# A change to a kernel

A Trainium2 kernel in raw Bass. Each change is traced through the code before it is run; then its result is given, and at the end why.

## The inputs

From the reference program:

~~~python
kernel_name = 'mk_vit_tower_cls_d1_tok_img256_3e24b0'
~~~

The reference program's inputs, by name, type and shape:

~~~text
x: float32 [32, 256, 64, 64]
cls_tok: float32 [1, 1, 256]
L0_tok_ln_q_w: float32 [256]
L0_tok_ln_q_b: float32 [256]
L0_tok_Wq: float32 [256, 256]
L0_tok_ln_kv_w: float32 [256]
L0_tok_ln_kv_b: float32 [256]
L0_tok_Wkv: float32 [512, 256]
L0_tok_proj_w: float32 [256, 256]
L0_tok_proj_b: float32 [256]
L0_attn_W_ih: float32 [256, 256]
L0_attn_W_hh: float32 [256, 256]
L0_attn_b_ih: float32 [256]
L0_attn_b_hh: float32 [256]
L0_ffn_router_w: float32 [8, 256]
L0_ffn_w1: float32 [8, 256, 256]
L0_ffn_b1: float32 [8, 256]
L0_ffn_w2: float32 [8, 256, 256]
L0_ffn_b2: float32 [8, 256]
~~~

## The kernel

This version passes the check below. Parts that the changes do not touch are left out, as marked.

~~~python
from contextlib import ExitStack
import concourse.bass as bass
from concourse import mybir
P = 128
F32 = mybir.dt.float32
F16 = mybir.dt.float16
ALU = mybir.AluOpType
ACT = mybir.ActivationFunctionType
X = mybir.AxisListType.X
B, C, IMG, STRIDE = 32, 256, 64, 4
HEADS, E = 8, 8
NPIX = STRIDE * STRIDE
D = C // HEADS
CC = C // P
TOKS = (IMG // STRIDE) ** 2
UNITS = B * TOKS // P
HALVES = TOKS // P
GP = P // NPIX
G = P // GP
PIX = P * NPIX
XBUF = 4
PT = 64
WSC = 64.0
EPS = 1e-5
TPC = 4
CHUNKS = UNITS // TPC
class Turn:
    width = 1
    def __init__(self, j, k):
        self.j, self.k = j, k
        self.two = k % 2
    def count(self, per, plus):
        return self.j * (self.width * per) + (self.k * per + plus)
class Unit(Turn):
    width = XBUF
    def __init__(self, j, k):
        super().__init__(j, k)
        self.x = k % XBUF
    def before(self, n=1):
        return Unit(self.j, self.k - n)
class Chunk(Turn):
    width = 2
    def __init__(self, j, k, last=False):
        super().__init__(j, k)
        self.last = last
        self.tiles = 1 if last else TPC
        self.rows = B if last else P
        self.cols = self.tiles * self.rows
        self.fills = (self.tiles + 1) // 2
    def next(self):
        return Chunk(self.j, self.k + 1, isinstance(self.j, int) and self.j * 2 + self.k + 1 == CHUNKS)
def wait(eng, sem, unit, per, plus):
    v = unit.count(per, plus)
    if isinstance(v, int) and v <= 0:
        return
    eng.wait_ge(sem, v)
def wait_all(eng, waits):
    values = [(sem, unit.count(per, plus)) for sem, unit, per, plus in waits]
    for _, v in values:
        eng.compute_val(v)
    for sem, v in values:
        if not isinstance(v, int) or v > 0:
            eng.wait_ge(sem, v)
def over_slots(eng, slot, spare=0):
    last = UNITS // XBUF - 1
    for k in range(XBUF):
        slot(eng, Unit(0, k), True, k >= 1, k >= 2, k >= 3)
    with eng.Fori(0, last - spare) as j:
        for k in range(XBUF, 2 * XBUF):
            slot(eng, Unit(j, k), True, True, True, True)
    for n in range(spare):
        for k in range(XBUF, 2 * XBUF):
            slot(eng, Unit(last - spare + n, k), True, True, True, True)
    for k in range(3):
        slot(eng, Unit(last, XBUF + k), False, k < 1, k < 2, True)
def vit_tower(nc, xg, cls_tok, ln_q_w, ln_q_b, wqT, ln_kv_w, ln_kv_w_col, ln_kv_b, wk, wvT, projT, proj_b,
              wihT, whhT, b_ih, b_hh, routerT, w1, b1, w2, b2, ident_in, mask_in, iota_in, out):
    h2_dram = nc.dram_tensor("h2_dram", [UNITS, P, C], F32, kind="Internal").ap()
    ctx = ExitStack()
    with ctx:
        def sb(name, shape, dt=F32):
            return ctx.enter_context(nc.sbuf_tensor(name, shape, dt))
        def sem(name):
            return ctx.enter_context(nc.semaphore(name))
        ident = sb("ident", [P, P])
# ... lines 86 to 101 left out
        ih_s = sb("ih_s", [P, CC, C])
        hh_s = sb("hh_s", [P, CC, C])
# ... lines 104 to 112 left out
        def sa(name, shape, dt=F32):
            return stage_a.enter_context(nc.sbuf_tensor(name, shape, dt))
# ... lines 115 to 131 left out
        sc2 = sa("sc2", [P, G, HEADS])
# ... lines 133 to 162 left out
        xnT = sa("xnT", [P, CC, P + 1])
        hT = [sa(f"hT{i}", [P, CC, P + 1]) for i in range(2)]
        h2 = sa("h2", [P, C])
        pbank = [ctx.enter_context(nc.psum_tensor(f"bank{i}", [P, 512], F32)) for i in range(8)]
        TX, US, ZB, MI = pbank[0:2], pbank[2:4], pbank[4:6], pbank[6:8]
# ... lines 168 to 188 left out
        NCONST = 17
# ... lines 190 to 211 left out
        def load_x(sp, u, ahead):
            n = u.j * XBUF + (u.k + ahead)
            n = n if isinstance(n, int) else sp.snap(n, min_val=0, max_val=UNITS - 1)
            t = Unit(u.j, u.k + ahead - XBUF)
            if not (isinstance(t.j, int) and t.j * XBUF + t.k < 0):
                wait_all(sp, [(s["xT_ps"], t, 8, 8), (s["s_ps"], t, 2, 2), (s["r_done"], t, 1, 1)])
            k = (u.k + ahead) % XBUF
            sp.dma_start(x_s[k][:, :, :], xg[n]).then_inc(x_in[k], 16)
        def wait_x(eng, u):
            eng.wait_ge(x_in[u.x], u.j * 16 + (u.k // XBUF + 1) * 16)
        @block.sync
        def _(sp):
            sp.dma_start(x_s[0][:, :, :], xg[0]).then_inc(x_in[0], 16)
            sync_prep(sp)
            sp.dma_start(x_s[3][:, :, :], xg[3]).then_inc(x_in[3], 16)
            sp.wait_ge(s["w_ready_dve"], 1)
            sp.wait_ge(s["w_ready_act"], 1)
            for n in (1, 2):
                sp.dma_start(x_s[n][:, :, :], xg[n]).then_inc(x_in[n], 16)
            def slot(sp, u, front, mid, back, end):
                v, z = u.before(), u.before(3)
                if mid:
                    t = v.j * XBUF + v.k
                    if not isinstance(t, int) or t + XBUF < UNITS:
                        load_x(sp, v, XBUF)
                if end:
                    n = z.j * XBUF + z.k
                    n = n if isinstance(n, int) else sp.snap(n, min_val=0, max_val=UNITS - 1)
                    wait_all(sp, [(s["h2_done"], z, 1, 1)])
                    sp.dma_start(h2_dram[n], h2[:, :]).then_inc(s["h2_out"], 16)
            over_slots(sp, slot, 1)
            sp.wait_ge(s["h2_out"], 16 * UNITS)
        @block.gpsimd
        def _(pool):
# ... lines 246 to 248 left out
            for i in range(2):
                pool.memset(hT[i][:, :, :], 0.0).then_inc(s["avg_set"], 1)
            pool.memset(xnT[:, :, :], 0.0).then_inc(s["avg_set"], 1)
            pool.wait_ge(s["avg_set"], 6)
            pool.wait_ge(s["cls_dve"], 3)
            pool.tensor_tensor(crs, cve, half_neg[0:B, 0:1], ALU.pow).then_inc(s["cls_pool"], 1)
            STEPS = CC * P // PT
            def pooling(pool, u, c, q, q0):
                xv = x_s[u.x][:, c, :].rearrange("p (t n) -> p t n", n=NPIX)[:, q * PT:(q + 1) * PT, :]
                base = 3 * q0
                pool.tensor_tensor(add8[:, :, :], xv[:, :, 0:8], xv[:, :, 8:16], ALU.add).then_inc(s["pool_adds"], 1)
                wait(pool, s["pool_adds"], u, 3 * STEPS, base + 1)
                pool.tensor_tensor(add4[:, :, :], add8[:, :, 0:4], add8[:, :, 4:8], ALU.add).then_inc(s["pool_adds"], 1)
                wait(pool, s["pool_adds"], u, 3 * STEPS, base + 2)
                pool.tensor_tensor(add2[:, :, :], add4[:, :, 0:2], add4[:, :, 2:4], ALU.add).then_inc(s["pool_adds"], 1)
                wait(pool, s["pool_adds"], u, 3 * STEPS, base + 3)
                i = pool.tensor_tensor(r_s[u.two][:, c, q * PT:(q + 1) * PT], add2[:, :, 0], add2[:, :, 1], ALU.add)
                if q0 == STEPS - 1:
                    i.then_inc(s["r_done"], 1)
            def pool_part(pool, u, parts):
                for n in parts:
                    if n == 0:
                        wait_x(pool, u)
                        wait(pool, s["q_ps"], u, 1, -1)
                    pooling(pool, u, n // (P // PT), n % (P // PT), n)
            pool_part(pool, Unit(0, 0), range(STEPS))
            def slot(pool, u, front, mid, back, end):
                v, w, z = u.before(), u.before(2), u.before(3)
                nxt = Unit(u.j, u.k + 1)
                more = front and not (isinstance(u.j, int) and u.j * XBUF + u.k + 1 >= UNITS)
                if mid:
                    wait(pool, s["px_var"], v, 3, 3)
                    pool.tensor_tensor(rs_px[v.two][:, :], v_e[:, :], half_neg[:, :], ALU.pow).then_inc(s["rs_px_done"], 1)
                if front:
                    wait(pool, s["q_var"], u, 1, 1)
                    pool.tensor_tensor(qve[:, :], qmv[:, 1:2], eps_c[:, :], ALU.add).then_inc(s["qve_done"], 1)
                    wait(pool, s["qve_done"], u, 1, 1)
                    pool.tensor_tensor(q_rs[:, :], qve[:, :], half_neg[:, 0:1], ALU.pow).then_inc(s["q_rs_done"], 1)
                if back:
                    wait(pool, s["pc_split"], w, 2, 2)
                    for part, dst in ((pch, pdh), (pcl, pdl)):
                        pool.tensor_tensor(dst[:, :, :, :].rearrange("p g h t -> p (g h) t"),
                                           part[:, :, :].rearrange("p g h -> p (g h)").unsqueeze(2).to_broadcast([P, G * HEADS, GP]),
                                           mask16[:, :].unsqueeze(1).to_broadcast([P, G * HEADS, GP]),
                                           ALU.mult).then_inc(s["pd_done"], 1)
                if front:
                    wait(pool, s["rT_done"], u, 1, 1)
                    if isinstance(u.j, int) and u.j * XBUF + u.k == 0:
                        pool.wait_ge(s["w_ready_dve"], 1)
                    wait(pool, s["h_done"], u, 1, -3)
                    pool.tensor_tensor(rc[u.x][:, :], rT[:, :], cvec[:, :], ALU.add).then_inc(s["rc_done"], 1)
                if end:
                    wait(pool, s["h_var"], z, 1, 1)
                    pool.tensor_tensor(hve[:, :], hmv[:, 1:2], eps_c[:, :], ALU.add).then_inc(s["hve_done"], 1)
                    wait(pool, s["hve_done"], z, 1, 1)
                    pool.tensor_tensor(h_rs[:, :], hve[:, :], half_neg[:, 0:1], ALU.pow).then_inc(s["h_rs_done"], 1)
                if more:
                    pool_part(pool, nxt, range(STEPS))
                if end and z.two == 0:
                    wait(pool, s["hT_done"], z, 2, 2)
                    b = z.j * HALVES + z.k // HALVES
                    pool.tensor_copy(clsH[:, :, bass.ds(b, 1)], hT[0][:, :, P:P + 1]).then_inc(s["clsH_done"], 1)
            over_slots(pool, slot, 1)
        @block.scalar
        def _(act):
# ... lines 314 to 317 left out
            act.wait_ge(s["prep_pe"], 3)
            act.activation(vb_col, MI[0][:, 0:CC], ACT.Copy).then_inc(s["prep_act"], 1)
            act.wait_ge(s["cls_pe"], 1)
            act.activation(xnT[:, :, P:P + 1], MI[1][:, 0:CC * B].rearrange("p (c b) -> p c b", b=B)[:, :, 0:1],
                           ACT.Copy).then_inc(s["w_ready_act"], 1)
            def x_out(act, u, fills):
                for f in fills:
                    wait(act, s["xT_ps"], u, 8, f + 1)
                    act.activation(xTh[u.x][:, 2 * f:2 * f + 2, :],
                                   TX[f % 2][:, :].rearrange("p (g c) -> p g c", c=C), ACT.Copy).then_inc(s["xT_done"], 1)
            def z_out(act, w, fills):
                for f in fills:
                    wait(act, s["z_ps"], w, 4, f + 1)
                    c, half = f // 2, f % 2
                    act.activation(zh[:, c, :, half * 64:half * 64 + 64], ZB[f % 2][:, :].rearrange("p (h n) -> p h n", n=64),
                                   ACT.Copy, scale=1.0 / WSC).then_inc(s["z_done"], 1)
            def u_out(act, u, f):
                wait(act, s["u_ps"], u, 4, f + 1)
                if f == 0:
                    wait(act, s["s_ps"], u, 2, -2)
                c, hh = f // 2, f % 2
                act.activation(u_s[u.two][:, c, hh * 4:hh * 4 + 4, :].rearrange("p h t -> p (h t)"),
                               US[1][:, :], ACT.Copy, scale=C ** -0.5 / WSC).then_inc(s["u_done"], 1)
            def slot(act, u, front, mid, back, end):
                v, w, z = u.before(), u.before(2), u.before(3)
                if end:
                    wait(act, s["a_ps"], z, 1, 1)
                    act.activation(ag[:, :], MI[0][:, 0:C], ACT.Copy, scale=1.0 / WSC).then_inc(s["ag_done"], 1)
                if front:
                    wait(act, s["rT_ps"], u, 1, 1)
                    wait(act, s["rc_done"], u, 1, 0)
                    act.activation(rT[:, :], MI[1][:, 0:C], ACT.Copy, scale=1.0 / NPIX).then_inc(s["rT_done"], 1)
                    x_out(act, u, [0])
                if end:
                    wait(act, s["at_ps"], z, 1, 1)
                    act.activation(agT[:, :, :].rearrange("p c t -> p (c t)"), ZB[0][:, 0:C], ACT.Copy).then_inc(s["agT_done"], 1)
                if front:
                    x_out(act, u, [1, 2])
                    wait(act, s["qs_ps"], u, 1, 1)
                    act.activation(qsT[:, :, :].rearrange("p h t -> p (h t)"), MI[1][:, :].bitcast(F16),
                                   ACT.Copy).then_inc(s["qsT_done"], 1)
                    x_out(act, u, [3, 4])
                if end:
                    wait(act, s["nt_ps"], z, 1, 1)
                    act.activation(xnT[:, :, 0:P], MI[1][:, 0:C].rearrange("p (c t) -> p c t", t=P),
                                   ACT.Copy).then_inc(s["xnT_done"], 1)
                if front:
                    u_out(act, u, 0)
                    x_out(act, u, [5])
                if back:
                    z_out(act, w, [0])
                if end:
                    wait(act, s["h_ps"], z, 1, 1)
                    n = P + 1 if z.two == 0 else P
                    if z.two == 0:
                        b = z.j * HALVES + z.k // HALVES
                        if not (isinstance(b, int) and b == 0):
                            act.wait_ge(s["clsH_done"], b)
                    for m in range(CC):
                        act.activation(hT[z.two][:, m, 0:n], MI[0][:, m * 256:m * 256 + n], ACT.Tanh,
                                       bias=rnn_b[:, m:m + 1]).then_inc(s["hT_done"], 1)
                if back:
                    z_out(act, w, [1])
                if front:
                    u_out(act, u, 1)
                    x_out(act, u, [6])
                if back:
                    z_out(act, w, [2])
                if front:
                    u_out(act, u, 2)
                if back:
                    z_out(act, w, [3])
                if front:
                    x_out(act, u, [7])
                    u_out(act, u, 3)
                if mid:
                    wait(act, s["c_sub"], v, 1, 1)
                    act.activation(ex[:, :, :], lg[:, :, :], ACT.Exp).then_inc(s["ex_done"], 1)
            over_slots(act, slot)
        @block.tensor
        def _(pe):
            mm = pe.matmul
            pe.wait_ge(s["consts_in"], 16 * NCONST)
            pe.wait_ge(s["avg_set"], 6)
            pe.wait_ge(s["prep_dve"], 4)
            for i, w in ((0, sq), (1, sv)):
                for c in range(CC):
                    last = mm(US[i][:, 0:C], avg[:, :], w[:, c, :], start=(c == 0), stop=(c == CC - 1))
                last.then_inc(s["prep_pe"], 1)
            for m in range(CC):
                for c in range(CC):
                    last = mm(MI[0][:, m:m + 1], raw_v[:, c, m * P:(m + 1) * P], lkv_b[:, c:c + 1],
                              start=(c == 0), stop=(c == CC - 1))
            last.then_inc(s["prep_pe"], 1)
# ... lines 412 to 424 left out
            pe.wait_ge(s["w_ready_act"], 1)
            def x_turn(pe, u, fills):
                for f in fills:
                    wait(pe, s["tx_free"], u, 8, f - 1)
                    for i in range(2):
                        g = 2 * f + i
                        for c in range(CC):
                            last = pe.transpose(TX[f % 2][:, i * C + c * P:i * C + (c + 1) * P],
                                                x_s[u.x][:, c, g * P:(g + 1) * P], ident[:, :])
                    last.then_inc(s["xT_ps"], 1)
            def weigh(pe, w, fills):
                for f in fills:
                    c, half = f // 2, f % 2
                    if f == 0:
                        wait(pe, s["pd_done"], w, 2, 2)
                        wait(pe, s["tx_free"], w, 8, 8)
                    elif f >= 2:
                        wait(pe, s["z_low"], w, 4, f - 1)
                    bank = ZB[f % 2][:, :].rearrange("p (h n) -> p h n", n=64)
                    for i in range(8):
                        g = half * 8 + i
                        o = bank[:, :, i * GP:(i + 1) * GP]
                        hi, lo = xTh[w.x][:, g, c * P:(c + 1) * P], xTl[w.x][:, g, c * P:(c + 1) * P]
                        mm(o, hi, pdh[:, g, :, :], start=True, stop=False)
                        mm(o, hi, pdl[:, g, :, :], start=False, stop=False)
                        last = mm(o, lo, pdh[:, g, :, :], start=False, stop=True)
                    last.then_inc(s["z_ps"], 1)
            def score(pe, v, quarter):
                f = quarter // 2
                if quarter == 0:
                    wait(pe, s["u_done"], v, 4, 4)
                if quarter % 2 == 0:
                    wait(pe, s["s_masked"], v, 2, f)
                for i in range(4 * (quarter % 2), 4 * (quarter % 2) + 4):
                    g = f * 8 + i
                    for c in range(CC):
                        last = mm(US[0][:, i * 64:(i + 1) * 64], x_s[v.x][:, c, g * P:(g + 1) * P],
                                  u_s[v.two][:, c, :, g * GP:(g + 1) * GP], start=(c == 0), stop=(c == CC - 1))
                if quarter % 2:
                    last.then_inc(s["s_ps"], 1)
            def project(pe, u, f):
                if f == 0:
                    wait(pe, s["qsT_done"], u, 1, 1)
                wait(pe, s["u_done"], u, 4, f)
                c, hh = f // 2, f % 2
                for i in range(4):
                    h = hh * 4 + i
                    last = mm(US[1][:, i * P:(i + 1) * P], wk_st[:, h, c * P:(c + 1) * P], qsT[:, h, :],
                              start=True, stop=True)
                last.then_inc(s["u_ps"], 1)
            def recur(pe, z):
                n = P + 1 if z.two == 0 else P
                for m in range(CC):
                    o = MI[0][:, m * 256:m * 256 + n]
                    for c in range(CC):
                        mm(o, hh_s[:, c, m * P:(m + 1) * P], hT[z.two][:, c, 0:n], start=(c == 0), stop=False)
                    if m == 0:
                        wait(pe, s["xnT_done"], z, 1, 1)
                    for c in range(CC):
                        last = mm(o, ih_s[:, c, m * P:(m + 1) * P], xnT[:, c, 0:n], start=False, stop=(c == CC - 1))
                last.then_inc(s["h_ps"], 1)
            def slot(pe, u, front, mid, back, end):
                v, w, z = u.before(), u.before(2), u.before(3)
                if front:
                    wait_x(pe, u)
                    x_turn(pe, u, [0])
                    wait(pe, s["r_done"], u, 1, 1)
                    wait(pe, s["h2_done"], z, 1, 0)
                    for c in range(CC):
                        last = pe.transpose(MI[1][:, c * P:(c + 1) * P], r_s[u.two][:, c, :], ident[:, :])
                    last.then_inc(s["rT_ps"], 1)
                if end:
                    wait(pe, s["ag_done"], z, 1, 1)
                    if back:
                        wait(pe, s["c_sub"], w, 1, 1)
                    for c in range(CC):
                        last = pe.transpose(ZB[0][:, c * P:(c + 1) * P], ag[:, c * P:(c + 1) * P], ident[:, :])
                    last.then_inc(s["at_ps"], 1)
                if mid:
                    score(pe, v, 0)
                if front:
                    x_turn(pe, u, [1])
                if back:
                    wait(pe, s["p_done"], w, 1, 1)
                    pe.transpose(ZB[1][:, 0:P], pr[:, :, :].rearrange("p t n -> p (t n)"), ident[:, :]).then_inc(s["pt_ps"], 1)
                if mid:
                    score(pe, v, 1)
                if front:
                    x_turn(pe, u, [2])
                    for c in range(CC):
                        last = mm(MI[0][:, 0:C], r_s[u.two][:, c, :], wq_s[:, c, :], start=(c == 0), stop=(c == CC - 1))
                    last.then_inc(s["q_ps"], 1)
                if end:
# ... lines 518 to 521 left out
                if front:
                    x_turn(pe, u, [3])
                if mid:
                    score(pe, v, 2)
                if front:
                    wait(pe, s["q_split"], u, 3, 3)
                    wait(pe, s["rT_done"], u, 1, 1)
                    q16 = MI[1][:, :].bitcast(F16)
                    for h in range(HEADS):
                        last = pe.transpose(q16[:, h * P:(h + 1) * P], qs[:, h, :, :].rearrange("p a d -> p (a d)"),
                                            ident16[:, :])
                    last.then_inc(s["qs_ps"], 1)
                    x_turn(pe, u, [4])
                if mid:
                    score(pe, v, 3)
                if end:
                    wait(pe, s["xn_done"], z, 1, 1)
                    if front:
                        wait(pe, s["qsT_done"], u, 1, 1)
                    for c in range(CC):
                        last = pe.transpose(MI[1][:, c * P:(c + 1) * P], xn[:, c * P:(c + 1) * P], ident[:, :])
                    last.then_inc(s["nt_ps"], 1)
                if front:
                    project(pe, u, 0)
                    x_turn(pe, u, [5])
                if back:
                    weigh(pe, w, [0])
                if end:
                    if front:
                        wait(pe, s["q_done"], u, 1, 1)
                    recur(pe, z)
                if back:
                    weigh(pe, w, [1])
                if front:
                    project(pe, u, 1)
                    x_turn(pe, u, [6])
                if back:
                    weigh(pe, w, [2])
                if front:
                    project(pe, u, 2)
                if back:
                    weigh(pe, w, [3])
                if end:
                    wait(pe, s["hT_done"], z, 2, 2)
                    for c in range(CC):
                        last = pe.transpose(MI[1][:, c * P:(c + 1) * P], hT[z.two][:, c, 0:P], ident[:, :])
                    last.then_inc(s["ht_ps"], 1)
                if mid:
                    wait(pe, s["sc_done"], v, 1, 1)
                    if back:
                        wait(pe, s["z_low"], w, 4, 3)
                    pe.transpose(ZB[0][:, 0:P], sc2[:, :, :].rearrange("p g h -> p (g h)"), ident[:, :]).then_inc(s["c_ps"], 1)
                if front:
                    x_turn(pe, u, [7])
                    project(pe, u, 3)
                if back:
                    wait(pe, s["z_low"], w, 4, 4)
                    if not end:
                        wait(pe, s["q_done"], u, 1, 1)
                    for h in range(HEADS):
                        o = MI[0][:, h * D:(h + 1) * D]
                        for c in range(CC):
                            wh, wl = wvh[:, c, h * D:(h + 1) * D], wvl[:, c, h * D:(h + 1) * D]
                            mm(o, zh[:, c, h, :], wh, start=(c == 0), stop=False)
                            mm(o, zh[:, c, h, :], wl, start=False, stop=False)
                            last = mm(o, zl[:, c, h, :], wh, start=False, stop=(c == CC - 1))
                    last.then_inc(s["a_ps"], 1)
            over_slots(pe, slot)
        @block.vector
        def _(dve):
            n = [0]
            def chain(ins):
                n[0] += 1
                ins.then_inc(s["prep_dve"], 1)
                dve.wait_ge(s["prep_dve"], n[0])
# ... lines 597 to 608 left out
            dve.wait_ge(s["cls_pool"], 1)
            dve.tensor_scalar(cxn, cls_row[:, :], cmv[:, 0:1], crs, ALU.subtract, ALU.mult).then_inc(s["cls_dve"], 1)
            dve.wait_ge(s["wk_in"], 64)
            chain(dve.tensor_tensor(stage_wk32, stage_wk, lkv_w_row[:, :].unsqueeze(1).to_broadcast([P, HEADS, C]), ALU.mult))
# ... lines 613 to 628 left out
            chain(dve.tensor_copy(qb_row[:, :], ZB[0][:, 0:C]))
            dve.tensor_tensor(cvec[:, :], ZB[1][:, 0:C], projb_row[:, :], ALU.add).then_inc(s["w_ready_dve"], 1)
            def x_low(dve, u, fills):
                for f in fills:
                    wait(dve, s["xT_done"], u, 8, f + 1)
                    dve.tensor_tensor(xTl[u.x][:, 2 * f:2 * f + 2, :].rearrange("p g c -> p (g c)"), TX[f % 2][:, :],
                                      xTh[u.x][:, 2 * f:2 * f + 2, :].rearrange("p g c -> p (g c)"), ALU.subtract)
                    for i in range(2):
                        ins = dve.bn_stats(st[:, 2 * f + i, :], TX[f % 2][:, i * C:(i + 1) * C])
                    ins.then_inc(s["tx_free"], 1)
            def z_out_low(dve, w, fills):
                for f in fills:
                    wait(dve, s["z_done"], w, 4, f + 1)
                    c, half = f // 2, f % 2
                    dve.scalar_tensor_tensor(zl[:, c, :, half * 64:half * 64 + 64], ZB[f % 2][:, :].rearrange("p (h n) -> p h n", n=64),
                                             1.0 / WSC, zh[:, c, :, half * 64:half * 64 + 64], ALU.mult,
                                             ALU.subtract).then_inc(s["z_low"], 1)
            def unmask(dve, v, f):
                wait(dve, s["s_ps"], v, 2, f + 1)
                dve.tensor_tensor(sm[:, :, :], US[0][:, :].rearrange("p (a t) -> p a t", t=GP),
                                  mask[:, :].unsqueeze(1).to_broadcast([P, G // 2 * HEADS, GP]), ALU.mult).then_inc(s["s_masked"], 1)
                wait(dve, s["s_masked"], v, 2, f + 1)
                dve.tensor_reduce(sc[:, f * 8:f * 8 + 8, :].rearrange("p g h -> p (g h)"), sm[:, :, :], X,
                                  ALU.add).then_inc(s["s_summed"], 1)
            def slot(dve, u, front, mid, back, end):
                v, w, z = u.before(), u.before(2), u.before(3)
                if back:
                    wait(dve, s["ex_done"], w, 1, 1)
                    dve.tensor_reduce(den[:, :], ex[:, :, :], X, ALU.add).then_inc(s["p_sum"], 1)
                    wait(dve, s["p_sum"], w, 1, 1)
                    dve.reciprocal(rden[:, :], den[:, :]).then_inc(s["p_rec"], 1)
# ... lines 660 to 671 left out
                if back:
# ... lines 673 to 679 left out
                    wait(dve, s["pc_split"], w, 2, 1)
                    dve.tensor_tensor(pcl[:, :, :], pc[:, :, :], pch[:, :, :], ALU.subtract).then_inc(s["pc_split"], 1)
                if mid:
                    unmask(dve, v, 0)
                if front:
# ... lines 685 to 692 left out
                    wait(dve, s["q_split"], u, 3, 1)
                    dve.tensor_tensor(qs[:, :, 1, :], qv, qs[:, :, 0, :], ALU.subtract).then_inc(s["q_split"], 1)
                    wait(dve, s["q_split"], u, 3, 2)
                    dve.tensor_copy(qs[:, :, 2:4, :], qs[:, :, 0:2, :]).then_inc(s["q_split"], 1)
                if end:
                    wait(dve, s["pj_ps"], z, 1, 1)
                    wait(dve, s["rc_done"], z, 1, 1)
                    wait(dve, s["h2_done"], z, 1, 0)
                    dve.tensor_tensor(h_s[:, :], US[1][:, 0:C], rc[z.x][:, :], ALU.add).then_inc(s["h_done"], 1)
                    wait(dve, s["h_done"], z, 1, 1)
                    dve.bn_stats(hst[:, :], h_s[:, :]).then_inc(s["h_stat"], 1)
                    wait(dve, s["hve_done"], z, 1, 0)
                    wait(dve, s["h_stat"], z, 1, 1)
                    dve.memset(held[:, :], 0.0)
                    dve.bn_aggr(hmv[:, :], hst[:, :]).then_inc(s["h_var"], 1)
                if front:
                    x_low(dve, u, [3])
                    x_low(dve, u, [4])
                if end:
                    wait(dve, s["h_rs_done"], z, 1, 1)
                    dve.tensor_scalar(xn[:, :], h_s[:, :], hmv[:, 0:1], h_rs[:, 0:1], ALU.subtract,
                                      ALU.mult).then_inc(s["xn_done"], 1)
                if mid:
                    unmask(dve, v, 1)
                    wait(dve, s["s_summed"], v, 2, 2)
                    wait(dve, s["rs_px_done"], v, 1, 1)
                    dve.tensor_tensor(sc2[:, :, :], sc[:, :, :], rs_px[v.two][:, :].unsqueeze(2).to_broadcast([P, G, HEADS]),
                                      ALU.mult).then_inc(s["sc_done"], 1)
                if front:
                    x_low(dve, u, [5])
                if back:
                    z_out_low(dve, w, [0, 1])
                if front:
                    x_low(dve, u, [6])
                if back:
                    z_out_low(dve, w, [2, 3])
                if mid:
                    wait(dve, s["c_ps"], v, 1, 1)
                    cv = ZB[0][:, 0:P].rearrange("p (t n) -> p t n", n=NPIX)
                    dve.tensor_reduce(mx[:, :], cv, X, ALU.max).then_inc(s["c_max"], 1)
                    wait(dve, s["c_max"], v, 1, 1)
                    dve.tensor_tensor(lg[:, :, :], cv, mx[:, :].unsqueeze(2).to_broadcast([P, GP, NPIX]),
                                      ALU.subtract).then_inc(s["c_sub"], 1)
                if end:
                    wait(dve, s["ht_ps"], z, 1, 1)
                    wait(dve, s["h2_out"], z, 16, 0)
                    dve.tensor_tensor(h2[:, :], MI[1][:, 0:C], h_s[:, :], ALU.add).then_inc(s["h2_done"], 1)
                if front:
                    x_low(dve, u, [7])
                    wait(dve, s["tx_free"], u, 8, 8)
                    dve.tensor_tensor(v_b[:, :], st[:, :, 1], st[:, :, 4], ALU.subtract).then_inc(s["px_ve_done"], 1)
                    dve.tensor_tensor(v_c[:, :], st[:, :, 2], st[:, :, 5], ALU.add).then_inc(s["px_ve_done"], 1)
                    wait(dve, s["px_ve_done"], u, 2, 2)
                    dve.scalar_tensor_tensor(v_d[:, :], v_b[:, :], C / 4.0, v_b[:, :], ALU.mult, ALU.mult).then_inc(s["px_var"], 1)
                    wait(dve, s["px_var"], u, 3, 1)
                    dve.tensor_tensor(v_a[:, :], v_d[:, :], v_c[:, :], ALU.add).then_inc(s["px_var"], 1)
                    wait(dve, s["px_var"], u, 3, 2)
                    wait(dve, s["rs_px_done"], u, 1, 0)
# ... lines 751 to 763 left out
        WST = 4
# ... lines 765 to 780 left out
        CL = pbank[7]
# ... lines 782 to 788 left out
        ROUTE = 24
        YF = 2 * (E + 1)
        def over_chunks(eng, chunk):
            chunk(eng, Chunk(0, 0))
            half = (CHUNKS - 2) // 2
            with eng.Fori(0, half) as j:
                for k in (1, 2):
                    chunk(eng, Chunk(j, k))
            chunk(eng, Chunk(half, 1))
            chunk(eng, Chunk(half, 2, True))
# ... lines 799 to 801 left out
        def _(sp):
            chunks_in = h2_dram.rearrange("(n i) p c -> n p i c", i=TPC)
            def load_h(n, k):
                sp.dma_start(hc[k][:, :, :], chunks_in[n]).then_inc(hc_in[k], 16)
            load_h(0, 0)
            load_h(1, 1)
            sp.dma_start(rt32[:, :, :], routerT.rearrange("(c p) e -> p c e", p=P)).then_inc(s["ew_in"], 16)
            sp.dma_start(b2_s[:, :], b2).then_inc(s["ew_in"], 16)
            sp.dma_start(iota8[:, :, :], iota_in.rearrange("p (i e) -> p i e", e=E)).then_inc(s["ew_in"], 16)
            for n in range(2 * E):
                if n >= WST:
                    sp.wait_ge(s["w_lo"], n - WST + 1)
                w = w1 if n % 2 == 0 else w2
                sp.dma_start(wst[n % WST][:, :, :], w[n // 2].rearrange("(c p) n -> p c n", p=P)).then_inc(w_in[n % WST], 16)
            def chunk(sp, ch):
                if ch.last:
                    wait(sp, s["y_done"], ch, YF, E + 1)
                    sp.dma_start(out[:, 0, :], acc[ch.two][0:B, 0, :]).then_inc(out_done[0], 16)
                    return
                n = ch.j * 2 + ch.k
                imgs = [ch.j * (2 * TPC // HALVES) + (ch.k * (TPC // HALVES) + i) for i in range(TPC // HALVES)]
                if not isinstance(n, int):
                    imgs = [sp.snap(i, min_val=0, max_val=B - 1) for i in imgs]
                if not isinstance(n, int) or n + 2 < CHUNKS:
                    m = n + 2 if isinstance(n, int) else sp.snap(n + 2, min_val=0, max_val=CHUNKS - 1)
                    wait_all(sp, [(s["base_done"], ch, 1, 1)])
                    load_h(m, ch.two)
                wait_all(sp, [(s["y_done"], ch, YF, YF)])
                for i, img in enumerate(imgs):
                    sp.dma_start(out[img, 1:TOKS + 1, :].rearrange("(t p) c -> p t c", p=P),
                                 acc[ch.two][:, i * HALVES:(i + 1) * HALVES, :]).then_inc(out_done[ch.two], 16)
            chunk(sp, Chunk(0, 0))
            half = (CHUNKS - 2) // 2
            with sp.Fori(0, half - 1) as j:
                for k in (1, 2):
                    chunk(sp, Chunk(j, k))
            for k in (1, 2):
                chunk(sp, Chunk(half - 1, k))
            chunk(sp, Chunk(half, 1))
            chunk(sp, Chunk(half, 2, True))
            sp.wait_ge(out_done[0], 16 * (B // 2 + 1))
            sp.wait_ge(out_done[1], 16 * (B // 2))
        def wait_h(eng, ch):
            if ch.last:
                eng.wait_ge(s["cls_h"], 1)
            else:
                eng.wait_ge(hc_in[ch.two], ch.j * 16 + (ch.k // 2 + 1) * 16)
        @block2.gpsimd
        def _(pool):
            def prep(pool, ch):
                n, t = ch.rows, ch.tiles
                wait(pool, s["e_ve"], ch, 1, 1)
                pool.tensor_tensor(ers[0:n, 0:t], eve[0:n, 0:t], half_neg[0:n, 0:t], ALU.pow).then_inc(s["e_rs"], 1)
                wait(pool, s["tok_done"], ch, TPC, t)
                stored = (ch.j + ch.k // 2) * (16 * TPC // HALVES)
                if not isinstance(stored, int) or stored > 0:
                    pool.wait_ge(out_done[ch.two], stored)
                pool.tensor_tensor(acc[ch.two][0:n, 0:t, :], hc[ch.two][0:n, 0:t, :], tok[ch.two][0:n, 0:t, :],
                                   ALU.add).then_inc(s["base_done"], 1)
            prep(pool, Chunk(0, 0))
            def chunk(pool, ch):
                if not ch.last:
                    nxt = ch.next()
                    prep(pool, nxt)
            over_chunks(pool, chunk)
        @block2.scalar
        def _(act):
            def turned(act, ch):
                for c in range(CC):
                    wait(act, s["tt_ps"], ch, CC, c + 1)
                    act.activation(th[ch.two][:, c, 0:ch.cols], TT[c][:, 0:ch.cols], ACT.Copy).then_inc(s["th_done"], 1)
            def route_exp(act, ch):
                n, t = ch.rows, ch.tiles
                wait(act, s["route"], ch, ROUTE, 2)
                act.activation(small["le"][0:n, 0:t, :], small["ls"][0:n, 0:t, :], ACT.Exp,
                               scale=1.0 / WSC).then_inc(s["le_done"], 1)
            def gates_turned(act, ch):
                wait(act, s["ct_ps"], ch, 1, 1)
                act.activation(cT[:, 0:ch.cols], TT[0][0:E, 0:ch.cols], ACT.Copy).then_inc(s["cT_done"], 1)
            def gelus(act, ch, e):
                for m in range(CC):
                    wait(act, s["l1_ps"], ch, 2 * E, 2 * e + m + 1)
                    for dst, done in ((g32, "g32_done"), (gh, "gh_done")):
                        act.activation(dst[e % 2][:, m, 0:ch.cols], L1[m][:, 0:ch.cols], ACT.Gelu,
                                       bias=b1_s[:, e, m:m + 1], scale=1.0 / WSC).then_inc(s[done], 1)
            act.wait_ge(s["rt_lo"], 1)
            turned(act, Chunk(0, 0))
            route_exp(act, Chunk(0, 0))
            gates_turned(act, Chunk(0, 0))
            def chunk(act, ch):
                for e in range(E):
                    if not ch.last:
                        if e == 4:
                            turned(act, ch.next())
                        if e == 7:
                            route_exp(act, ch.next())
                    gelus(act, ch, e)
                if not ch.last:
                    gates_turned(act, ch.next())
            over_chunks(act, chunk)
# ... lines 902 to 904 left out
            def turn(pe, ch):
                n = ch.rows
                wait(pe, s["cT_done"], ch, 1, 0)
                wait(pe, s["tl_done"], ch, CC, 0)
                for c in range(CC):
                    for i in range(ch.tiles):
                        wait(pe, s["tok_done"], ch, TPC, i + 1)
                        last = pe.transpose(TT[c][:, i * n:(i + 1) * n], tok[ch.two][0:n, i, c * P:(c + 1) * P], ident[0:n, 0:n])
                    last.then_inc(s["tt_ps"], 1)
# ... lines 914 to 925 left out
            def gates(pe, ch):
                n = ch.rows
                wait(pe, s["comb_done"], ch, 1, 1)
                for i in range(ch.tiles):
                    last = pe.transpose(TT[0][0:E, i * n:(i + 1) * n], comb[0:n, i, :], ident[0:n, 0:n])
                last.then_inc(s["ct_ps"], 1)
            def first(pe, ch, e):
                for m in range(CC):
                    wait(pe, s["gh_done"], ch, 2 * E, 2 * e + m - 1)
                    o = L1[m][:, 0:ch.cols]
                    for c in range(CC):
                        wh, wl = w1h[:, e, c, m * P:(m + 1) * P], w1l[:, e, c, m * P:(m + 1) * P]
                        xh, xl = th[ch.two][:, c, 0:ch.cols], tl[ch.two][:, c, 0:ch.cols]
                        mm(o, wh, xh, start=(c == 0), stop=False)
                        mm(o, wh, xl, start=False, stop=False)
                        last = mm(o, wl, xh, start=False, stop=(c == CC - 1))
                    last.then_inc(s["l1_ps"], 1)
            def out_fill(pe, ch, step, p):
                f = step * ch.fills + p
                wait(pe, s["y_done"], ch, YF, f - 1)
                return Y[f % 2]
            def bias2(pe, ch):
                n = ch.rows
                wait(pe, s["cT_done"], ch, 1, 1)
                for p in range(ch.fills):
                    bank = out_fill(pe, ch, 0, p)
                    for i in range(2 * p, min(2 * p + 2, ch.tiles)):
                        last = mm(bank[0:n, (i % 2) * C:(i % 2 + 1) * C], cT[:, i * n:(i + 1) * n], b2_s[:, :], start=True, stop=True)
                    last.then_inc(s["y_ps"], 1)
# ... lines 955 to 996 left out
        def _(dve):
            def stats(dve, ch):
                n = ch.rows
                wait_h(dve, ch)
                for i in range(ch.tiles):
                    dve.bn_stats(est[0:n, i, :], hc[ch.two][0:n, i, :]).then_inc(s["e_stat"], 1)
                wait(dve, s["e_stat"], ch, TPC, ch.tiles)
                dve.memset(held[:, :], 0.0)
                for i in range(ch.tiles):
                    dve.bn_aggr(emv[0:n, i, :], est[0:n, i, :]).then_inc(s["e_var"], 1)
                wait(dve, s["e_var"], ch, TPC, ch.tiles)
                dve.tensor_scalar(eve[0:n, 0:ch.tiles], emv[0:n, 0:ch.tiles, 1], EPS, None, ALU.add).then_inc(s["e_ve"], 1)
            def normal(dve, ch):
                n = ch.rows
                wait(dve, s["e_rs"], ch, 1, 1)
                for i in range(ch.tiles):
                    dve.tensor_scalar(tok[ch.two][0:n, i, :], hc[ch.two][0:n, i, :], emv[0:n, i, 0:1], ers[0:n, i:i + 1],
                                      ALU.subtract, ALU.mult).then_inc(s["tok_done"], 1)
            def low(dve, ch):
                for c in range(CC):
                    wait(dve, s["th_done"], ch, CC, c + 1)
                    dve.tensor_tensor(tl[ch.two][:, c, 0:ch.cols], TT[c][:, 0:ch.cols], th[ch.two][:, c, 0:ch.cols],
                                      ALU.subtract).then_inc(s["tl_done"], 1)
            def route(dve, ch, part):
                n, t = ch.rows, ch.tiles
                S = {k: a[0:n, 0:t, :] for k, a in small.items()}
                T = {k: a[0:n, 0:t] for k, a in tiny.items()}
# ... lines 1024 to 1026 left out
                def step(ins):
                    count[0] += 1
                    ins.then_inc(s["route"], 1)
                    wait(dve, s["route"], ch, ROUTE, count[0])
# ... lines 1031 to 1060 left out
            def gelu_low(dve, ch, e):
                for m in range(CC):
                    wait(dve, s["g32_done"], ch, 2 * E, 2 * e + m + 1)
                    wait(dve, s["gh_done"], ch, 2 * E, 2 * e + m + 1)
                    dve.tensor_tensor(gl[e % 2][:, m, 0:ch.cols], g32[e % 2][:, m, 0:ch.cols], gh[e % 2][:, m, 0:ch.cols],
                                      ALU.subtract).then_inc(s["gl_done"], 1)
            def add_out(dve, ch, step):
                n = ch.rows
# ... lines 1069 to 1085 left out
            def prep(dve, ch):
                stats(dve, ch)
                normal(dve, ch)
# ... lines 1089 to 1093 left out
            dve.wait_ge(s["rt_hi"], 1)
            dve.tensor_tensor(rtl[:, :, :], rt32[:, :, :], rth[:, :, :], ALU.subtract).then_inc(s["rt_lo"], 1)
            low(dve, Chunk(0, 0))
            route(dve, Chunk(0, 0), 0)
            route(dve, Chunk(0, 0), 1)
            def split(n):
                e = n // 2
                hi, lo = (w1h, w1l) if n % 2 == 0 else (w2h, w2l)
                dve.wait_ge(w_in[n % WST], 16 * (n // WST + 1))
                dve.tensor_scalar(hi[:, e, :, :], wst[n % WST][:, :, :], WSC, None, ALU.mult).then_inc(s["w_hi"], 1)
                dve.wait_ge(s["w_hi"], n + 1)
                dve.scalar_tensor_tensor(lo[:, e, :, :], wst[n % WST][:, :, :], WSC, hi[:, e, :, :], ALU.mult,
                                         ALU.subtract).then_inc(s["w_lo"], 1)
            def chunk(dve, ch):
                zero = isinstance(ch.j, int) and ch.j == 0 and ch.k == 0
# ... lines 1109 to 1132 left out
def kernel(x, cls_tok, L0_tok_ln_q_w, L0_tok_ln_q_b, L0_tok_Wq, L0_tok_ln_kv_w, L0_tok_ln_kv_b, L0_tok_Wkv,
# ... lines 1134 to 1143 left out
    def col(a):
        return np.asarray(a).reshape(C // P, P).T
    arrays = {
# ... lines 1147 to 1157 left out
        "iota_in": np.tile(np.arange(E, dtype=np.float32) - E, (P, TPC)),
# ... lines 1159 to 1161 left out
    args = [nc.dram_tensor(k, v.shape, mb.dt.from_np(v.dtype), kind="ExternalInput").ap() for k, v in arrays.items()]
    out = nc.dram_tensor("tower_out", (B, TOKS + 1, C), mb.dt.from_np(np.dtype("float32")), kind="ExternalOutput").ap()
# ... lines 1164 to 1167 left out
~~~

## The check

Each version is built for the chip and then run in the instruction-level simulator with its race detector on. The run must end, and the outputs must be finite and agree with the reference within bounds. A version can fail by a data race, a semaphore race, a deadlock, NaN or inf, wrong values, a read of memory that it has not written, or a refusal by the build. The simulator fills memory that was never written with NaN and refuses most reads of bytes that still belong to an earlier tile.

## Change 1, to the kernel above

~~~diff
--- before.py
+++ after.py
@@ -352,20 +352,24 @@
                     wait(act, s["at_ps"], z, 1, 1)
                     act.activation(agT[:, :, :].rearrange("p c t -> p (c t)"), ZB[0][:, 0:C], ACT.Copy).then_inc(s["agT_done"], 1)
                 if front:
-                    x_out(act, u, [1, 2])
+                    x_out(act, u, [1, 2, 3])
                     wait(act, s["qs_ps"], u, 1, 1)
                     act.activation(qsT[:, :, :].rearrange("p h t -> p (h t)"), MI[1][:, :].bitcast(F16),
                                    ACT.Copy).then_inc(s["qsT_done"], 1)
-                    x_out(act, u, [3, 4])
+                    x_out(act, u, [4])
+                    u_out(act, u, 0)
                 if end:
                     wait(act, s["nt_ps"], z, 1, 1)
                     act.activation(xnT[:, :, 0:P], MI[1][:, 0:C].rearrange("p (c t) -> p c t", t=P),
                                    ACT.Copy).then_inc(s["xnT_done"], 1)
-                if front:
-                    u_out(act, u, 0)
+                if back:
+                    z_out(act, w, [0])
+                if front:
                     x_out(act, u, [5])
                 if back:
-                    z_out(act, w, [0])
+                    z_out(act, w, [1])
+                if front:
+                    u_out(act, u, 1)
                 if end:
                     wait(act, s["h_ps"], z, 1, 1)
                     n = P + 1 if z.two == 0 else P
@@ -376,10 +380,7 @@
                     for m in range(CC):
                         act.activation(hT[z.two][:, m, 0:n], MI[0][:, m * 256:m * 256 + n], ACT.Tanh,
                                        bias=rnn_b[:, m:m + 1]).then_inc(s["hT_done"], 1)
-                if back:
-                    z_out(act, w, [1])
-                if front:
-                    u_out(act, u, 1)
+                if front:
                     x_out(act, u, [6])
                 if back:
                     z_out(act, w, [2])
@@ -387,12 +388,12 @@
                     u_out(act, u, 2)
                 if back:
                     z_out(act, w, [3])
-                if front:
-                    x_out(act, u, [7])
-                    u_out(act, u, 3)
                 if mid:
                     wait(act, s["c_sub"], v, 1, 1)
                     act.activation(ex[:, :, :], lg[:, :, :], ACT.Exp).then_inc(s["ex_done"], 1)
+                if front:
+                    x_out(act, u, [7])
+                    u_out(act, u, 3)
             over_slots(act, slot)
         @block.tensor
         def _(pe):
@@ -453,6 +454,7 @@
                 f = quarter // 2
                 if quarter == 0:
                     wait(pe, s["u_done"], v, 4, 4)
+                    wait(pe, s["c_sub"], v, 1, 0)
                 if quarter % 2 == 0:
                     wait(pe, s["s_masked"], v, 2, f)
                 for i in range(4 * (quarter % 2), 4 * (quarter % 2) + 4):
@@ -472,17 +474,17 @@
                     last = mm(US[1][:, i * P:(i + 1) * P], wk_st[:, h, c * P:(c + 1) * P], qsT[:, h, :],
                               start=True, stop=True)
                 last.then_inc(s["u_ps"], 1)
-            def recur(pe, z):
+            def recur(pe, z, m):
                 n = P + 1 if z.two == 0 else P
-                for m in range(CC):
-                    o = MI[0][:, m * 256:m * 256 + n]
-                    for c in range(CC):
-                        mm(o, hh_s[:, c, m * P:(m + 1) * P], hT[z.two][:, c, 0:n], start=(c == 0), stop=False)
-                    if m == 0:
-                        wait(pe, s["xnT_done"], z, 1, 1)
-                    for c in range(CC):
-                        last = mm(o, ih_s[:, c, m * P:(m + 1) * P], xnT[:, c, 0:n], start=False, stop=(c == CC - 1))
-                last.then_inc(s["h_ps"], 1)
+                o = MI[0][:, m * 256:m * 256 + n]
+                for c in range(CC):
+                    mm(o, hh_s[:, c, m * P:(m + 1) * P], hT[z.two][:, c, 0:n], start=(c == 0), stop=False)
+                if m == 0:
+                    wait(pe, s["xnT_done"], z, 1, 1)
+                for c in range(CC):
+                    last = mm(o, ih_s[:, c, m * P:(m + 1) * P], xnT[:, c, 0:n], start=False, stop=(c == CC - 1))
+                if m == CC - 1:
+                    last.then_inc(s["h_ps"], 1)
             def slot(pe, u, front, mid, back, end):
                 v, w, z = u.before(), u.before(2), u.before(3)
                 if front:
@@ -495,8 +497,6 @@
                     last.then_inc(s["rT_ps"], 1)
                 if end:
                     wait(pe, s["ag_done"], z, 1, 1)
-                    if back:
-                        wait(pe, s["c_sub"], w, 1, 1)
                     for c in range(CC):
                         last = pe.transpose(ZB[0][:, c * P:(c + 1) * P], ag[:, c * P:(c + 1) * P], ident[:, :])
                     last.then_inc(s["at_ps"], 1)
@@ -534,6 +534,10 @@
                     x_turn(pe, u, [4])
                 if mid:
                     score(pe, v, 3)
+                if front:
+                    if end:
+                        wait(pe, s["h_done"], z, 1, 1)
+                    project(pe, u, 0)
                 if end:
                     wait(pe, s["xn_done"], z, 1, 1)
                     if front:
@@ -541,19 +545,24 @@
                     for c in range(CC):
                         last = pe.transpose(MI[1][:, c * P:(c + 1) * P], xn[:, c * P:(c + 1) * P], ident[:, :])
                     last.then_inc(s["nt_ps"], 1)
-                if front:
-                    project(pe, u, 0)
+                if back:
+                    weigh(pe, w, [0])
+                if front:
                     x_turn(pe, u, [5])
-                if back:
-                    weigh(pe, w, [0])
                 if end:
                     if front:
                         wait(pe, s["q_done"], u, 1, 1)
-                    recur(pe, z)
+                    recur(pe, z, 0)
                 if back:
                     weigh(pe, w, [1])
                 if front:
                     project(pe, u, 1)
+                if mid:
+                    wait(pe, s["sc_done"], v, 1, 1)
+                    pe.transpose(US[0][:, 0:P], sc2[:, :, :].rearrange("p g h -> p (g h)"), ident[:, :]).then_inc(s["c_ps"], 1)
+                if end:
+                    recur(pe, z, 1)
+                if front:
                     x_turn(pe, u, [6])
                 if back:
                     weigh(pe, w, [2])
@@ -561,18 +570,14 @@
                     project(pe, u, 2)
                 if back:
                     weigh(pe, w, [3])
+                if front:
+                    x_turn(pe, u, [7])
                 if end:
                     wait(pe, s["hT_done"], z, 2, 2)
                     for c in range(CC):
                         last = pe.transpose(MI[1][:, c * P:(c + 1) * P], hT[z.two][:, c, 0:P], ident[:, :])
                     last.then_inc(s["ht_ps"], 1)
-                if mid:
-                    wait(pe, s["sc_done"], v, 1, 1)
-                    if back:
-                        wait(pe, s["z_low"], w, 4, 3)
-                    pe.transpose(ZB[0][:, 0:P], sc2[:, :, :].rearrange("p g h -> p (g h)"), ident[:, :]).then_inc(s["c_ps"], 1)
-                if front:
-                    x_turn(pe, u, [7])
+                if front:
                     project(pe, u, 3)
                 if back:
                     wait(pe, s["z_low"], w, 4, 4)
@@ -707,38 +712,42 @@
                     dve.bn_aggr(hmv[:, :], hst[:, :]).then_inc(s["h_var"], 1)
                 if front:
                     x_low(dve, u, [3])
-                    x_low(dve, u, [4])
                 if end:
                     wait(dve, s["h_rs_done"], z, 1, 1)
                     dve.tensor_scalar(xn[:, :], h_s[:, :], hmv[:, 0:1], h_rs[:, 0:1], ALU.subtract,
                                       ALU.mult).then_inc(s["xn_done"], 1)
+                if front:
+                    x_low(dve, u, [4])
                 if mid:
                     unmask(dve, v, 1)
                     wait(dve, s["s_summed"], v, 2, 2)
                     wait(dve, s["rs_px_done"], v, 1, 1)
                     dve.tensor_tensor(sc2[:, :, :], sc[:, :, :], rs_px[v.two][:, :].unsqueeze(2).to_broadcast([P, G, HEADS]),
                                       ALU.mult).then_inc(s["sc_done"], 1)
+                if back:
+                    z_out_low(dve, w, [0])
                 if front:
                     x_low(dve, u, [5])
                 if back:
-                    z_out_low(dve, w, [0, 1])
-                if front:
-                    x_low(dve, u, [6])
-                if back:
-                    z_out_low(dve, w, [2, 3])
+                    z_out_low(dve, w, [1])
                 if mid:
                     wait(dve, s["c_ps"], v, 1, 1)
-                    cv = ZB[0][:, 0:P].rearrange("p (t n) -> p t n", n=NPIX)
+                    cv = US[0][:, 0:P].rearrange("p (t n) -> p t n", n=NPIX)
                     dve.tensor_reduce(mx[:, :], cv, X, ALU.max).then_inc(s["c_max"], 1)
                     wait(dve, s["c_max"], v, 1, 1)
                     dve.tensor_tensor(lg[:, :, :], cv, mx[:, :].unsqueeze(2).to_broadcast([P, GP, NPIX]),
                                       ALU.subtract).then_inc(s["c_sub"], 1)
+                if front:
+                    x_low(dve, u, [6])
+                if back:
+                    z_out_low(dve, w, [2, 3])
+                if front:
+                    x_low(dve, u, [7])
                 if end:
                     wait(dve, s["ht_ps"], z, 1, 1)
                     wait(dve, s["h2_out"], z, 16, 0)
                     dve.tensor_tensor(h2[:, :], MI[1][:, 0:C], h_s[:, :], ALU.add).then_inc(s["h2_done"], 1)
                 if front:
-                    x_low(dve, u, [7])
                     wait(dve, s["tx_free"], u, 8, 8)
                     dve.tensor_tensor(v_b[:, :], st[:, :, 1], st[:, :, 4], ALU.subtract).then_inc(s["px_ve_done"], 1)
                     dve.tensor_tensor(v_c[:, :], st[:, :, 2], st[:, :, 5], ALU.add).then_inc(s["px_ve_done"], 1)
~~~

### Trace

1. The hunks in order.
- Act `slot`: `x_out` 3 moves before `qs_ps`; `u_out(u,0)` moves before the `nt_ps` wait; `z_out(w,[0])`, `z_out(w,[1])` and `u_out(u,1)` move before the tanh; `ex` moves before `x_out` 7 and `u_out(u,3)`.
- `score`: gains `wait(pe, s["c_sub"], v, 1, 0)` for US[0].
- `recur`: takes one `m` per call (MI[0] columns m*256 on); `h_ps` only at m = CC-1.
- PE: the `c_sub` wait before the `ag` transpose (ZB[0]) goes.
- PE: `project(u,0)` moves before the `xn` transpose, with a new `h_done` wait for z (US[1]).
- PE: `weigh` 0 moves before `x_turn` 5; the `sc2` transpose goes from ZB[0] to US[0] between the two `recur` calls, and the `z_low` 3 wait goes; `x_turn` 7 moves before the `hT` transpose.
- DVE: `xn` before `x_low` 4; `z_out_low` 0 and 1 split; softmax reads US[0] before `x_low` 6; `x_low` 7 before `h2`.

2. Does US[0] have a safe owner at each handover? PE per slot writes score quarters 0-1, quarters 2-3, then c of the same v. Quarter 2 waits `s_masked` at 2v+1, so the first half has been read. The c transpose waits `sc_done` v; DVE emits that op after waiting `s_summed` 2v+2, whose reductions follow `s_masked` 2v+2. All reads of the scores are over. The next write is quarter 0 of unit v+1, which waits `c_sub` >= v+1, so DVE's last read of `cv` is complete; the `mx` read was waited through `c_max`. For v = 0 the value is 0 and `wait` returns. For slot u = 5, v = 4: `c_sub` >= 4 means units 0..3 done. In the last mid slot v = 255, the value is 255. Closed at every trip.

3. Were the removed ZB[0] waits needed for anything else? ZB[0] now carries ag of z, then z fills 0 and 2 of w. At slot u the ag transpose follows the previous slot's `wait(pe, s["z_low"], w, 4, 4)`, there for the unit now called z. All four fills were read by DVE, and `z_low` follows `z_done`, so Act's reads are over too. The removed waits guarded only c. `weigh` 0 after agT: with front, PE has waited `qsT_done`, emitted by Act after `agT`; the projection lines between are left out. In the tail, `xn_done` z follows `pj_ps`, whose matmul takes agT; its wait is on left-out lines, and the hunk does not move it.

4. US[1] with the earlier `project(u,0)`: it overwrites the projection of z that DVE adds into `h_s`. The new `h_done` wait for z covers that read. When u = 0..2, end is false and there is no projection. The previous unit's fill 3 was read by `u_out`, covered by `u_done` v 4. Later fills wait `u_done` f. Ordered.

5. `recur` split: can other matmuls disturb the bank? The m=0 group opens and closes inside one call, in columns 0..128. Between calls PE writes ZB[1], US[1] and US[0], never MI[0]. The m=1 start clears written-bits over the bank; the PSUM page of the Trainium skill says this clears bits, not data, so the finished m=0 sums stay. Act reads the sums in MI[0] only after `h_ps`, and then overwrites `hT[z.two]`; both calls have read it. `xnT_done` is waited at m=0 and holds for m=1.

6. MI[1]: rT, q16, xn, hT in turn. q16 waits `rT_done`; xn waits `qsT_done`; hT waits `hT_done` z 2,2, and Act issues tanh after xnT, with recur already having waited `xnT_done`. The next rT transpose waits `h2_done` for the preceding z. In the tail, `xn_done` follows DVE's own `h2_done` wait. The moved `x_turn` 7 touches only TX[1], gated by `tx_free` 8u+6.

7. SBUF reuse. `u_s[u.two]`: fill 0 waits `s_ps` 2u-2, so unit u-2 is scored. `zh`: Act waits `z_ps` of w, issued by PE after the previous A-product; TensorE matmuls complete in program order per the TensorE page. `ex`: DVE's reads of w lead to `p_done` w, which PE waits before it issues c of v, which precedes `c_sub` v, so Act's rewrite is behind them. `lg` is rewritten only after `ex_done` of the prior unit. `sc2` is rewritten after the prior `c_ps`.

8. Cycle check, full slot. Act's `x_out` 3 needs `x_turn` 3, which needs `tx_free` 8u+2, hence `x_out` 0 and 1, already issued. It needs no qsT. `x_out` 4 needs `tx_free` 8u+3. `u_out` 0 needs `project` 0: that needs qsT (issued), score 2 (`s_masked` 2v+1, DVE's `unmask` 0, earlier) and `h_done` z, before which DVE stops only for early work and `pj_ps`. PE issued pj before. DVE `x_low` 3 then has `xT_done` 4.

9. Next, `xn_done` needs pool's `h_rs`, then `nt_ps`, `xnT`. `weigh` 0 gives Act `z_out` 0; `x_turn` 5 needs `tx_free` 8u+4, DVE's `x_low` 3, done. Act goes on through `x_out` 5, `z_out` 1. DVE does `unmask` 1 (`s_ps` from score 3, issued before `project` 0), sc2, `z_low` 0, `x_low` 5, `z_low` 1. PE's `project` 1 needs `u_out` 0, already passed. The c transpose needs `sc_done`, which DVE issues before its first z wait. PE's second `recur` releases tanh.

10. End of slot: `x_turn` 6 needs `tx_free` 8u+5 (`x_low` 4, before sc2). `weigh` 2 needs `z_low` 1, `project` 2 needs `u_out` 1, `weigh` 3 needs `z_low` 2 (DVE's fill 1, before the `c_ps` wait). `x_turn` 7 needs `x_low` 5. Act's `ex` needs `c_sub`, which DVE makes before `x_low` 6, so `x_out` 7 is not stuck. DVE then takes `x_low` 7, and `ht_ps` needs only tanh. `project` 3 needs `u_out` 2. The graph closes without a cycle.

11. Thin slots: u = 0 runs front only; `project` 0 follows qsT and Act's `u_out` 0 follows it. u = 1 adds mid: c waits sc2, and Act's `ex` waits `c_sub`. Tail k=0 has mid, back and end without front; k=1 drops mid, and US[1] was already freed by tail k=0's `xn_done` wait; k=2 runs end only, with both recur halves printed. No awaited increment disappears.

12. Operands: c is a 128-column fp32 transpose in a 512-column bank, and VectorE reads it with one PSUM input. New waits use existing semaphores that only grow. Left-out lines, parts of the vector slot included, are not moved by the diff.

13. Weighing: no unordered access, missing increment or cycle was found. The riskiest new access is score quarter 0 over c in US[0], closed by `wait(pe, s["c_sub"], v, 1, 0)`; next is `project(u,0)` over pj, closed by the `h_done` wait. The forecast is a pass.

Verdict before the run: it passes the check (chance of passing: 90 in 100).

### Result

The version passed the check.

## Why change 1 passed

A near version failed with a data race:

~~~text
PsumBankConflict: PSUM bank conflict (core 0): PE WRITE(bank3) and the earlier DVE READ(bank3) both use PSUM bank 3, partitions 0-31, and nothing orders them: the earlier instruction is DVE instruction #186 and engine PE is only synchronized with DVE instructions through #185.
Prior Instruction I-4333 : DVE TensorTensor wait:S[rc_done]>=1 out=[dt.float32@h_s_set:[[256, 128], [1, 256]]] in=[dt.float32@bank3_set:[[512, 128], [1, 256]], dt.float32@rc0_set:[[256, 128], [1, 256]]] op=AluOpType.add  update:S[h_done]++1
[cut]
~~~

From that version to this one:

~~~diff
--- before.py
+++ after.py
@@ -536,4 +536,6 @@
                     score(pe, v, 3)
                 if front:
+                    if end:
+                        wait(pe, s["h_done"], z, 1, 1)
                     project(pe, u, 0)
                 if end:
~~~

The easiest break is `project(pe, u, 0)`, which now stands before `wait(pe, s["xn_done"], z, 1, 1)`. It writes `US[1]`, bank 3, where DVE still reads the projection of z in `dve.tensor_tensor(h_s[:, :], US[1][:, 0:C], rc[z.x][:, :], ALU.add)`. Before the change, the `xn_done` wait stood first, and DVE makes `xn` only after `h_done`, so it covered that read. The added `wait(pe, s["h_done"], z, 1, 1)` now does.

The near version lacks only that wait. Its message names this DVE read of bank 3 with `rc0`, updating `h_done`. With `S[rc_done]>=1` that is z = 0, first met in slot u = 3. PE was synchronized only through DVE #185, the read is #186, and the PE write is `project` fill 0, the first PE write to bank 3 after the place where the wait was added. The rule that two engines need an order per bank and quadrant comes from the message and the Trainium skill's PSUM page.

The other new sharing, c in `US[0]`, holds by `sc_done` before the transpose and `wait(pe, s["c_sub"], v, 1, 0)` before the next scores.

On a chip. No chip run of this version is shown, and a pass in the simulator leaves that open.

The trace in hindsight. The forecast was right. Step 4 decided it: it named the overwrite of the projection and the `h_done` wait, which the near run confirms. Step 2 is false in "In the last mid slot v = 255, the value is 255": `UNITS` is 32 * 256 / 128 = 64, so v = 63 and the value is 63. Step 1 is false in listing `z_out(w,[0])` among those that "move before the tanh": it already stood before it and moved ahead of `x_out` 5. Neither affects the verdict. Steps 3, 4, 7 and 8 rest partly on left-out lines for pj, `p_done` and the early vector work. The pass settles the doubts about races and a cycle in the simulator only.

To carry over. When a matmul into a shared PSUM bank moves ahead of a semaphore wait, check whether that wait also covered another engine's read of the bank, and find the wait that now covers it.
